# A change to a kernel

A Trainium2 kernel in raw Bass. Each change is traced through the code before it is run; then its result is given, and at the end why.

## The inputs

From the reference program:

~~~python
kernel_name = 'mk_audio_tower_d1_tok_audfeat512_r4_4b8731'
~~~

The reference program's inputs, by name, type and shape:

~~~text
x: float32 [32, 375, 128]
L0_tok_W: float32 [128, 128]
L0_tok_b: float32 [128]
L0_attn_Wu: float32 [384, 128]
L0_attn_bu: float32 [384]
L0_attn_Wv: float32 [384, 128]
L0_attn_bv: float32 [384]
L0_attn_Wo: float32 [128, 384]
L0_attn_bo: float32 [128]
L0_attn_Wp: float32 [128, 1]
L0_attn_bp: float32 [128]
L0_attn_Wl: float32 [3, 128, 128]
L0_attn_bl: float32 [3, 128]
L0_attn_Wr: float32 [384, 128]
L0_attn_br: float32 [384]
L0_ffn_Wg: float32 [128, 8]
L0_ffn_bg: float32 [8]
L0_ffn_W1: float32 [8, 128, 512]
L0_ffn_b1: float32 [8, 512]
L0_ffn_W2: float32 [8, 512, 128]
L0_ffn_b2: float32 [8, 128]
~~~

## The kernel

This version passes the check below. Parts that the changes do not touch are left out, as marked.

~~~python
from contextlib import ExitStack
import concourse.bass as bass
from concourse import mybir
F32 = mybir.dt.float32
F32R = mybir.dt.float32r
I32 = mybir.dt.int32
U32 = mybir.dt.uint32
ALU = mybir.AluOpType
ACT = mybir.ActivationFunctionType
P = 128
B, L, D = 32, 375, 128
K = 128
LO = L - K + 1
HALF = LO // 2
NB = 2
TOK = NB * LO
T = B // NB
PAIRS = T // 2
CH = 384
MC = CH // P
NE, FF = 8, 512
FC = FF // P
# ... lines 23 to 29 stand in the diff
def build(nc, x, feat, mats, cols, rows, b1, w1, w2, out):
    h_dram = nc.dram_tensor("h_dram", [T, P, TOK], F32).ap()
    xn_dram = nc.dram_tensor("xn_dram", [T, P, 2, TOK], F32).ap()
    u_dram = nc.dram_tensor("u_dram", [T, P, MC, TOK], F32).ap()
    lag_dram = nc.dram_tensor("lag_dram", [CH, LAGS], F32).ap()
    o_dram = nc.dram_tensor("o_dram", [CH, B, LO], F32).ap()
    comb_dram = nc.dram_tensor("comb_dram", [2, NE * GROUPS, HALF], F32).ap()
    with ExitStack() as ctx:
        def sem(name):
            return ctx.enter_context(nc.semaphore(name))
        def in_sbuf(stack):
            return lambda name, shape, dt=F32: stack.enter_context(nc.sbuf_tensor(name, shape, dt))
        bank = [ctx.enter_context(nc.psum_tensor(f"bank{i}", [P, 512], F32)) for i in range(8)]
        sb = in_sbuf(ctx)
# ... lines 44 to 46 left out
        centre = sb("centre", [P, P])
        mean_mat = sb("mean_mat", [P, P])
        ident = sb("ident", [P, P])
        row_mean = sb("row_mean", [1, P])
        eps_col = sb("eps_col", [P, 1])
# ... lines 52 to 75 stand in the diff
        ee = [fb(f"ee{s}", [P, NB, LO - 1]) for s in range(2)]
        sc = [fb(f"sc{s}", [P, NB, L]) for s in range(2)]
        ht = [fb(f"ht{s}", [P, TOK]) for s in range(2)]
        sq1 = [fb(f"sq1{s}", [P, TOK]) for s in range(2)]
        lnv1 = [fb(f"lnv1{s}", [P, TOK]) for s in range(2)]
        y01 = [fb(f"y01{s}", [P, TOK]) for s in range(2)]
        ys1 = [fb(f"ys1{s}", [P, TOK]) for s in range(2)]
        nt1 = [fb(f"nt1{s}", [P, TOK]) for s in range(2)]
        xn1 = [fb(f"xn1{s}", [P, TOK]) for s in range(2)]
        hl1 = [fb(f"hl1{s}", [P, 2, TOK], F32R) for s in range(2)]
        first.close()
        second = ExitStack()
# ... lines 88 to 105 stand in the diff
        h2 = [sb(f"h2{s}", [P, TOK]) for s in range(2)]
        sq2 = sb("sq2", [P, TOK])
        lnv2 = sb("lnv2", [P, TOK])
        y02 = sb("y02", [P, TOK])
        ys2 = sb("ys2", [P, TOK])
        nt2 = sb("nt2", [P, TOK])
        xn2 = sb("xn2", [P, TOK])
        hl3 = [sb(f"hl3{s}", [P, 2, TOK], F32R) for s in range(2)]
# ... lines 114 to 118 left out
        gap = sb("gap", [HALF, GROUPS])
        ed = sb("ed", [HALF, GROUPS])
        es = sb("es", [HALF, GROUPS])
        pr = sb("pr", [HALF, 2, GROUPS])
        oh = sb("oh", [HALF, 2, GROUPS, NE])
# ... lines 124 to 129 stand in the diff
        scaled = [sb(f"scaled{r}", [P, TOK]) for r in range(2)]
        acc = [sb(f"acc{s}", [P, TOK]) for s in range(2)]
        mats_in, cols_in, feat_in = sem("mats_in"), sem("cols_in"), sem("feat_in")
        consts = sem("consts")
        iota_done = sem("iota_done")
        z_done, tau_done, coef_steps = sem("z_done"), sem("tau_done"), sem("coef_steps")
        fold_mm, fold_hi, fold_lo = sem("fold_mm"), sem("fold_hi"), sem("fold_lo")
        lag_h, lag_sq, lag_ms, lag_rms = sem("lag_h"), sem("lag_sq"), sem("lag_ms"), sem("lag_rms")
        lag_add, lag_inv, lag_g, lag_mm = sem("lag_add"), sem("lag_inv"), sem("lag_g"), sem("lag_mm")
        lag_out, lag_stored = sem("lag_out"), sem("lag_stored")
        x_in = [sem(f"x_in{s}") for s in range(2)]
        conv_steps, conv_done = sem("conv_steps"), sem("conv_done")
        h_done, xc_done, sq_done, var_done = sem("h_done"), sem("xc_done"), sem("sq_done"), sem("var_done")
        ln_done, y0_done, ys_done = sem("ln_done"), sem("y0_done"), sem("ys_done")
        nt_done, w_done, xn_done = sem("nt_done"), sem("w_done"), sem("xn_done")
        hi_done, lo_done = sem("hi_done"), sem("lo_done")
        stored1 = [sem(f"stored1{s}") for s in range(2)]
        xn_in = [sem(f"xn_in{s}") for s in range(2)]
        uv_mm, uv_act = sem("uv_mm"), sem("uv_act")
# ... lines 149 to 158 stand in the diff
        nt2_done, w2s, xn2_done, hi2, lo2 = (sem(n) for n in ("nt2_done", "w2s", "xn2_done", "hi2", "lo2"))
        gate_mm, gate_steps, gap_exp, comb_done, combT, cT_done = (
            sem(n) for n in ("gate_mm", "gate_steps", "gap_exp", "comb_done", "combT", "cT_done"))
        comb_stored = [sem(f"comb_stored{s}") for s in range(2)]
        cb_in = [sem(f"cb_in{s}") for s in range(2)]
# ... lines 164 to 170 stand in the diff
            return col_sb[:, c:c + 1]
        block = ctx.enter_context(nc.Block())
        @block.sync
        def _(sp):
# ... lines 175 to 181 stand in the diff
            sp.dma_start(featT[:], feat).then_inc(feat_in, 16)
            for s in range(2):
                sp.dma_start(xt[s][:], x[:, NB * s:NB * s + NB, :]).then_inc(x_in[s], 16)
            sp.wait_ge(lag_out, MC)
            sp.dma_start(lag_dram.rearrange("(m p) n -> p m n", p=P), lag_sb[:]).then_inc(lag_stored, 16)
            def tokens(i, more):
                for s in range(2):
                    t = 2 * i + s
                    if more:
                        sp.wait_ge(conv_done, 2 * t + 2)
                        sp.dma_start(xt[s][:], x[:, bass.ds(NB * (t + 2), NB), :]).then_inc(x_in[s], 16)
                for s in range(2):
                    t = 2 * i + s
                    sp.wait_ge(h_done, H_CR + 2 * t + 2)
                    sp.dma_start(h_dram[bass.ds(t, 1)].rearrange("a p n -> (a p) n"), ht[s][:]).then_inc(stored1[s], 16)
                    sp.wait_ge(hi_done, t + 1)
                    sp.wait_ge(lo_done, t + 1)
                    sp.dma_start(xn_dram[bass.ds(t, 1)].rearrange("a p k n -> (a p) k n"), hl1[s][:].bitcast(F32)).then_inc(stored1[s], 16)
# ... lines 200 to 202 left out
            for s in range(2):
                sp.wait_ge(stored1[s], ST_CR + 32 * PAIRS)
            for s in range(2):
                sp.dma_start(hl2[s][:].bitcast(F32), xn_dram[s]).then_inc(xn_in[s], 16)
            def project(i, more):
                for s in range(2):
                    t = 2 * i + s
                    sp.wait_ge(uv_act, UV_CR + 7 * t + 3)
                    sp.dma_start(u_dram[bass.ds(t, 1)].rearrange("a p m n -> (a p) m n"), ut[s][:]).then_inc(u_stored[s], 16)
                    if more:
                        sp.wait_ge(uv_mm, 7 * t + 7)
                        sp.dma_start(hl2[s][:].bitcast(F32), xn_dram[bass.ds(t + 2, 1)].rearrange("a p k n -> (a p) k n")
                                     ).then_inc(xn_in[s], 16)
            with sp.Fori(0, PAIRS - 1) as i:
                project(i, True)
# ... lines 218 to 255 stand in the diff
                    sp.dma_start(oo[s][:, c].rearrange("p (b l) -> p b l", b=NB),
                                 o_dram[P * c:P * c + P, bass.ds(NB * t, NB), :]).then_inc(uoh_in[s], 16)
                sp.dma_start(hh[s][:], h_dram[bass.ds(t, 1)].rearrange("a p n -> (a p) n")).then_inc(uoh_in[s], 16)
            def spread_comb(t, s, i):
                if not (isinstance(t, int) and t < 2):
# ... lines 261 to 263 left out
                sp.wait_ge(comb_stored[s], 16 * i + 16)
                flat = bass.AP(comb_dram.tensor, comb_dram.offset + s * NE * TOK, [[0, P], [1, NE * TOK]])
# ... lines 266 to 271 stand in the diff
                    t = 2 * i + s
                    if load:
# ... lines 274 to 285 left out
            for s in range(2):
                sp.wait_ge(out_stored[s], 16 * PAIRS)
        @block.gpsimd
        def _(pool):
            pool.memset(mean_mat[:], 1.0 / D).then_inc(consts, 1)
            pool.memset(row_mean[:], 1.0 / D).then_inc(consts, 1)
            pool.memset(centre[:], -1.0 / D).then_inc(consts, 1)
            pool.memset(ident[:], 0.0).then_inc(consts, 1)
            pool.wait_ge(consts, 4)
            pool.affine_select(out=centre[:], in_=centre[:], compare_op=ALU.not_equal, fill=1.0 - 1.0 / D,
                               base=0, pattern=[[-1, P]], channel_multiplier=1).then_inc(consts, 1)
            pool.affine_select(out=ident[:], in_=ident[:], compare_op=ALU.not_equal, fill=1.0,
                               base=0, pattern=[[-1, P]], channel_multiplier=1).then_inc(consts, 1)
            pool.iota(idx_i[:], pattern=[[-1, LAGS]], base=LO - 1, channel_multiplier=0).then_inc(iota_done, 1)
# ... lines 300 to 318 stand in the diff
                        if not first:
                            pool.wait_ge(out_stored[s], 16 * i)
                        src = h2[s]
                    else:
# ... lines 323 to 336 stand in the diff
                pe.matmul(ps, w_hi_, a_hi, start=start, stop=False)
                pe.matmul(ps, w_hi_, a_lo, start=False, stop=False)
                return pe.matmul(ps, w_lo_, a_hi, start=False, stop=stop)
            pe.wait_ge(mats_in, 16)
            pe.wait_ge(feat_in, 16)
            pe.matmul(bank[0][:, 0:B], m(M_TOK, P), featT[:], start=True, stop=True).then_inc(z_done, 1)
# ... lines 343 to 349 left out
            for layer in range(4):
                pe.wait_ge(lag_sq, layer + 1)
                pe.matmul(bank[3][:, 0:LAGS], mean_mat[:], r_sq[:], start=True, stop=True).then_inc(lag_ms, 1)
# ... lines 353 to 376 left out
            pe.wait_ge(xn_done, XN_CR + T)
            pe.wait_ge(lag_out, MC)
            def project(i):
                for s in range(2):
# ... lines 381 to 383 left out
                    for c in range(MC):
                        pe.wait_ge(uv_act, 7 * t + c + 1)
                        split_product(bank[c][:, 0:TOK], uvg_hi[:, P * c:P * c + P], uvg_lo[:, P * c:P * c + P],
                                      hi, lo, True, True).then_inc(uv_mm, 1)
                    for q in range(GROUPS):
# ... lines 389 to 391 left out
                        pe.matmul(ps, th, uvg_hi[:, CH:2 * CH], start=True, stop=False)
                        pe.matmul(ps, th, uvg_lo[:, CH:2 * CH], start=False, stop=False)
                        pe.matmul(ps, tl, uvg_hi[:, CH:2 * CH], start=False, stop=True).then_inc(uv_mm, 1)
            with pe.Fori(0, PAIRS) as i:
# ... lines 396 to 427 stand in the diff
                    pe.wait_ge(cT_done, t)
                for c in range(MC):
                    mm = pe.matmul(ATT[:, 0:TOK], m(M_O + P * c, P), uu[s][:, c], start=c == 0, stop=c == MC - 1)
                mm.then_inc(att_done, 1)
            def prep_xc(t, s):
                pe.wait_ge(h2_done, t + 1)
                if not (isinstance(t, int) and t < 1):
                    pe.wait_ge(xn2_done, t)
# ... lines 436 to 442 stand in the diff
                gh, gl = uvg_hi[:, 2 * CH:UVG], uvg_lo[:, 2 * CH:UVG]
                for q in range(GROUPS):
                    th = hl3[s][:, 0, HALF * q:HALF * q + HALF]
                    tl = hl3[s][:, 1, HALF * q:HALF * q + HALF]
# ... lines 447 to 450 left out
                mm.then_inc(gate_mm, 1)
            def prep_turn(t):
# ... lines 453 to 459 stand in the diff
                if f == 0 and not (isinstance(t, int) and t == 0 and e < 2):
                    pe.wait_ge(scaled_done, NE * t + e - 1)
                w = slice(P * f, P * f + P)
# ... lines 463 to 508 stand in the diff
            act.activation(coef[:, 0], bank[0][:, 0:B], ACT.Sigmoid, bias=tok_bias[:], scale=0.1).then_inc(tau_done, 1)
            HU = UVG // 2
            for k in range(2):
                act.wait_ge(fold_mm, k + 1)
                act.activation(uvg_hi[:, k * HU:(k + 1) * HU], bank[1 + k][:, 0:HU], ACT.Copy).then_inc(fold_hi, 1)
            act.wait_ge(iota_done, 3)
            act.activation(r_h[:], idx_f[:], ACT.Identity, bias=col(C_BP), scale=col(C_WP)).then_inc(lag_h, 1)
            for layer in range(4):
                act.wait_ge(lag_h, layer + 1)
                act.activation(r_sq[:], r_h[:], ACT.Square).then_inc(lag_sq, 1)
                act.wait_ge(lag_ms, layer + 1)
                act.activation(r_rms[:], bank[3][:, 0:LAGS], ACT.Sqrt).then_inc(lag_rms, 1)
                if layer < 3:
                    act.wait_ge(lag_mm, layer + 1)
                    act.activation(r_h[:], bank[4][:, 0:LAGS], ACT.Identity, bias=col(C_BL + layer)).then_inc(lag_h, 1)
# ... lines 524 to 528 left out
            def norm1(i):
                for s in range(2):
                    t = 2 * i + s
                    act.wait_ge(conv_done, 2 * t + 2)
                    act.wait_ge(stored1[s], 32 * i + ST_CR)
                    for b in range(NB):
                        act.activation(ht[s][:, LO * b:LO * b + LO], sc[s][:, b, K - 1:L], ACT.Copy,
                                       scale=tn[s][:, 2, b:b + 1]).then_inc(h_done, 1)
# ... lines 537 to 540 left out
                for s in range(2):
# ... lines 542 to 544 left out
                    act.activation(lnv1[s][:], bank[2 + s][:, 0:TOK], ACT.Ln, bias=eps_col[:]).then_inc(ln_done, 1)
                    act.wait_ge(ln_done, t + 1)
                    act.activation(y01[s][:], lnv1[s][:], ACT.Exp, scale=-0.5).then_inc(y0_done, 1)
                    act.wait_ge(y0_done, t + 1)
                    act.activation(ys1[s][:], y01[s][:], ACT.Square).then_inc(ys_done, 1)
                for s in range(2):
                    t = 2 * i + s
                    act.wait_ge(xn_done, XN_CR + t + 1)
                    act.activation(hl1[s][:, 0], xn1[s][:], ACT.Copy, bias=1.0).then_inc(hi_done, 1)
            with act.Fori(0, PAIRS) as i:
                norm1(i)
            def project(i):
                for s in range(2):
                    t = 2 * i + s
                    act.wait_ge(u_stored[s], 16 * i + DMA_CR)
                    for c in range(MC):
                        act.wait_ge(uv_mm, 7 * t + c + 1)
                        act.activation(ut[s][:, c], bank[c][:, 0:TOK], ACT.Silu).then_inc(uv_act, 1)
                    for q in range(GROUPS):
                        act.wait_ge(uv_mm, 7 * t + 4 + q)
                        act.activation(V[:, q % 2, :, bass.ds(NB * t + q // 2, 1)].rearrange("p c a -> p (c a)"),
                                       bank[3 + q][0:HALF, 0:CH], ACT.Silu).then_inc(uv_act, 1)
# ... lines 567 to 592 stand in the diff
                act.activation(y02[:], lnv2[:], ACT.Exp, scale=-0.5).then_inc(y0s, 1)
                act.wait_ge(y0s, t + 1)
                act.activation(ys2[:], y02[:], ACT.Square).then_inc(yss, 1)
            def prep_hi(t, s):
                act.wait_ge(xn2_done, t + 1)
                if not (isinstance(t, int) and t < 2):
                    act.wait_ge(up_mm, NE * FC * (t - 1))
                act.activation(hl3[s][:, 0], xn2[:], ACT.Copy, bias=1.0).then_inc(hi2, 1)
            def prep_exp(t):
                act.wait_ge(gate_steps, 2 * t + 2)
                act.activation(ed[:], gap[:], ACT.Exp).then_inc(gap_exp, 1)
# ... lines 604 to 614 stand in the diff
                    j = NE * FC * t + k
# ... lines 616 to 622 stand in the diff
            prep_exp(0)
            tile(0, 0, True)
            tile(1, 1, True)
            with act.Fori(1, PAIRS - 1) as i:
                for s in range(2):
                    tile(2 * i + s, s, True)
            tile(T - 2, 0, True)
            tile(T - 1, 1, False)
# ... lines 631 to 637 stand in the diff
            dve.wait_ge(iota_done, 2)
            dve.tensor_copy(idx_f[:], idx_i[:]).then_inc(iota_done, 1)
            dve.tensor_copy(iota_e[0:P], iota_i[:])
            n = 1
            def step(ins):
                nonlocal n
                n += 1
                ins.then_inc(coef_steps, 1)
# ... lines 646 to 656 left out
            for k in range(2):
                dve.wait_ge(fold_hi, k + 1)
                dve.tensor_tensor(uvg_lo[:, k * HU:(k + 1) * HU], bank[1 + k][:, 0:HU],
                                  uvg_hi[:, k * HU:(k + 1) * HU].bitcast(F32), ALU.subtract).then_inc(fold_lo, 1)
            for layer in range(4):
                dve.wait_ge(lag_rms, layer + 1)
                dve.tensor_scalar(r_rms[:], r_rms[:], 1e-8, None, ALU.add).then_inc(lag_add, 1)
# ... lines 664 to 667 left out
            def conv(i):
                for s in range(2):
# ... lines 670 to 673 left out
                    for b in range(NB):
# ... lines 675 to 678 left out
                        dve.tensor_tensor_scan(sc[s][:, b, 0:K], tn[s][:, 0, b:b + 1].to_broadcast([P, K]),
                                               xt[s][:, b, 0:K], 0.0, ALU.mult, ALU.add).then_inc(conv_steps, 1)
# ... lines 681 to 685 left out
            def norm1(i):
# ... lines 687 to 697 left out
                for s in range(2):
                    t = 2 * i + s
                    dve.wait_ge(hi_done, t + 1)
                    dve.scalar_tensor_tensor(hl1[s][:, 1], xn1[s][:], 1.0, hl1[s][:, 0].bitcast(F32),
                                             ALU.add, ALU.subtract).then_inc(lo_done, 1)
            conv(0)
            with dve.Fori(1, PAIRS) as i:
                conv(i)
# ... lines 706 to 725 stand in the diff
                if not (isinstance(t, int) and t < 2):
# ... lines 727 to 737 stand in the diff
                dve.scalar_tensor_tensor(xn2[:], XC[:, 0:TOK], -0.5, nt2[:], ALU.mult, ALU.mult).then_inc(xn2_done, 1)
            def prep_lo(t, s):
                dve.wait_ge(hi2, t + 1)
                dve.scalar_tensor_tensor(hl3[s][:, 1], xn2[:], 1.0, hl3[s][:, 0].bitcast(F32), ALU.add, ALU.subtract
                                         ).then_inc(lo2, 1)
            G_A = 2
            route_steps, top_steps = sem("route_steps"), sem("top_steps")
            def prep_top(t):
                dve.wait_ge(gate_mm, t + 1)
                dve.tensor_copy(lg[:], ATT[0:HALF, 0:NE * GROUPS].rearrange("p (g e) -> p g e", e=NE)
                                ).then_inc(gate_steps, 1)
                dve.wait_ge(gate_steps, G_A * t + 1)
# ... lines 750 to 755 stand in the diff
                    dve.max_index(topi[:, g], top[:, g], lg[:, g]).then_inc(top_steps, 1)
                dve.tensor_tensor(gap[:], top[:, :, 1], top[:, :, 0], ALU.subtract).then_inc(gate_steps, 1)
            def prep_comb(t):
# ... lines 759 to 764 left out
                dve.tensor_scalar(es[:], ed[:], 1.0, None, ALU.add).then_inc(route_steps, 1)
# ... lines 766 to 768 left out
                dve.tensor_tensor(pr[:, 1], ed[:], pr[:, 0], ALU.mult).then_inc(route_steps, 1)
                for j in range(2):
                    dve.tensor_tensor(oh[:, j], iota_e[0:HALF], bc(topf[:, :, j]), ALU.is_equal).then_inc(route_steps, 1)
                dve.wait_ge(route_steps, S * t + 6)
                for j in range(2):
                    dve.tensor_tensor(oh[:, j], oh[:, j], bc(pr[:, j]), ALU.mult).then_inc(route_steps, 1)
# ... lines 775 to 777 left out
                dve.tensor_tensor(comb[:].rearrange("p e g -> p g e"), oh[:, 0], oh[:, 1], ALU.add).then_inc(comb_done, 1)
            def prep_turn(t):
                dve.wait_ge(combT, t + 1)
                dve.tensor_copy(cT[:], ATT[0:NE * GROUPS, 64:64 + HALF]).then_inc(cT_done, 1)
            def scale(t, e, s, i):
                dve.wait_ge(down_mm, NE * FC * t + FC * e + FC)
# ... lines 784 to 830 stand in the diff
    from concourse.bass_utils import run_bass_kernel_spmd as run
    a = {k: np.asarray(v) for k, v in inputs.items()}
# ... lines 833 to 857 left out
~~~

## The check

Each version is built for the chip and then run in the instruction-level simulator with its race detector on. The run must end, and the outputs must be finite and agree with the reference within bounds. A version can fail by a data race, a semaphore race, a deadlock, NaN or inf, wrong values, a read of memory that it has not written, or a refusal by the build. The simulator fills memory that was never written with NaN and refuses most reads of bytes that still belong to an earlier tile.

## Change 1, to the kernel above

~~~diff
--- before.py
+++ after.py
@@ -23,7 +23,11 @@
 GROUPS = TOK // HALF
 LN_EPS = 1e-5
 SKEW = LO + HALF
-LAGS = 2 * LO
+LAGS = 512
+Q = 64
+QG = 4
+GR = CH // QG
+IT, GI = NE, GR // NE
 M_TOK, M_L0, M_R, M_UVG, M_O, M_END = 0, 128, 512, 896, 1672, 2056
 UVG = 2 * CH + NE
 C_TOKB, C_WP, C_BP, C_BL, C_BR, C_BO, C_B2, C_END = 0, 1, 2, 3, 6, 9, 10, 18
@@ -52,24 +56,29 @@
         iota_e = sb("iota_e", [P, GROUPS, NE])
         uvg_hi = sb("uvg_hi", [P, UVG], F32R)
         uvg_lo = sb("uvg_lo", [P, UVG], F32R)
+        lag_stack = ExitStack()
+        lb = in_sbuf(lag_stack)
+        idx_i = lb("idx_i", [P, LAGS], I32)
+        idx_f = lb("idx_f", [P, LAGS])
+        r_h = lb("r_h", [P, LAGS])
+        r_sq = lb("r_sq", [P, LAGS])
+        r_rms = lb("r_rms", [P, LAGS])
+        r_inv = lb("r_inv", [P, LAGS])
+        r_g = lb("r_g", [P, LAGS])
+        lag_sb = lb("lag_sb", [P, MC, LAGS])
+        featT = lb("featT", [P, B])
+        coef = lb("coef", [P, 3, B])
+        pw = lb("pw", [P, 8, B])
+        den = lb("den", [P, 7, B])
+        tok_bias = lb("tok_bias", [P, 1])
+        lag_stack.close()
+        w1_hi = sb("w1_hi", [P, NE, FF], F32R)
+        w1_lo = sb("w1_lo", [P, NE, FF], F32R)
         early = ExitStack()
         eb = in_sbuf(early)
         V = eb("V", [HALF, 2, CH, B])
-        featT = eb("featT", [P, B])
-        coef = eb("coef", [P, 3, B])
-        pw = eb("pw", [P, 8, B])
-        den = eb("den", [P, 7, B])
-        tok_bias = eb("tok_bias", [P, 1])
         first = ExitStack()
         fb = in_sbuf(first)
-        idx_i = fb("idx_i", [P, LAGS], I32)
-        idx_f = fb("idx_f", [P, LAGS])
-        r_h = fb("r_h", [P, LAGS])
-        r_sq = fb("r_sq", [P, LAGS])
-        r_rms = fb("r_rms", [P, LAGS])
-        r_inv = fb("r_inv", [P, LAGS])
-        r_g = fb("r_g", [P, LAGS])
-        lag_sb = fb("lag_sb", [P, MC, LAGS])
         iota_i = fb("iota_i", [P, GROUPS, NE], I32)
         xt = [fb(f"xt{s}", [P, NB, L]) for s in range(2)]
         tn = [fb(f"tn{s}", [P, 3, NB]) for s in range(2)]
@@ -88,18 +97,19 @@
         gb = in_sbuf(second)
         hl2 = [gb(f"hl2{s}", [P, 2, TOK], F32R) for s in range(2)]
         ut = [gb(f"ut{s}", [P, MC, TOK]) for s in range(2)]
+        second.close()
+        third = ExitStack()
+        hb = in_sbuf(third)
         TR = 4
-        skew = [gb(f"skew{r}", [HALF, 4, SKEW]) for r in range(TR)]
-        ot = [gb(f"ot{s}", [P, 4, LO]) for s in range(2)]
-        vst = [gb(f"vst{s}", [HALF, 2, 16, B]) for s in range(2)]
-        second.close()
+        skew = [hb(f"skew{r}", [P, QG, Q + Q + SKEW]) for r in range(TR)]
+        ot = [hb(f"ot{q}", [P, 4, LO]) for q in range(3)]
+        vst = [hb(f"vst{q}", [HALF, 2, 16, B]) for q in range(3)]
+        w1_raw = hb("w1_raw", [P, FF])
+        b1_raw = hb("b1_raw", [1, FF])
+        third.close()
         early.close()
-        w1_hi = sb("w1_hi", [P, NE, FF], F32R)
-        w1_lo = sb("w1_lo", [P, NE, FF], F32R)
         w2_hi = sb("w2_hi", [P, NE, FF], F32R)
         w2_lo = sb("w2_lo", [P, NE, FF], F32R)
-        wst = [sb(f"wst{s}", [P, FF]) for s in range(4)]
-        bst = [sb(f"bst{s}", [1, FF]) for s in range(2)]
         uu = [sb(f"uu{s}", [P, MC, TOK]) for s in range(2)]
         oo = [sb(f"oo{s}", [P, MC, TOK]) for s in range(2)]
         hh = [sb(f"hh{s}", [P, TOK]) for s in range(2)]
@@ -124,6 +134,9 @@
         comb = sb("comb", [HALF, NE, GROUPS])
         cT = sb("cT", [NE * GROUPS, HALF])
         cb = [sb(f"cb{s}", [P, NE, TOK]) for s in range(2)]
+        staging = ExitStack()
+        w2_raw = [in_sbuf(staging)(f"w2_raw{k}", [P, FF]) for k in range(2)]
+        staging.close()
         NR = 4
         hid_hi = [sb(f"hid_hi{r}", [P, TOK], F32R) for r in range(NR)]
         hid_lo = [sb(f"hid_lo{r}", [P, TOK], F32R) for r in range(NR)]
@@ -149,10 +162,11 @@
         u_stored = [sem(f"u_stored{s}") for s in range(2)]
         skew_in = [sem(f"skew_in{r}") for r in range(TR)]
         v_staged = sem("v_staged")
-        toep_mm, toep_a, toep_v = sem("toep_mm"), sem("toep_a"), sem("toep_v")
-        o_stored = [sem(f"o_stored{s}") for s in range(2)]
-        wst_in = [sem(f"wst_in{s}") for s in range(4)]
-        w1_mm, w_hi, w_lo = sem("w1_mm"), sem("w_hi"), sem("w_lo")
+        toep_mm, toep_out, skew_ready = sem("toep_mm"), sem("toep_out"), sem("skew_ready")
+        o_stored = [sem(f"o_stored{q}") for q in range(3)]
+        w1_in, w1_mm, w1_hi_done, w1_lo_done = (sem(n) for n in ("w1_in", "w1_mm", "w1_hi_done", "w1_lo_done"))
+        w2_in = [sem(f"w2_in{k}") for k in range(2)]
+        w2_hi_done, w2_lo_done = sem("w2_hi_done"), sem("w2_lo_done")
         uoh_in = [sem(f"uoh_in{s}") for s in range(2)]
         y_done, att_done, h2_done = sem("y_done"), sem("att_done"), sem("h2_done")
         xc2, sq2_done, var2, ln2, y0s, yss = (sem(n) for n in ("xc2", "sq2_done", "var2", "ln2", "y0s", "yss"))
@@ -164,7 +178,7 @@
         up_mm, hid_h, hid_l, down_mm = sem("up_mm"), sem("hid_h"), sem("hid_l"), sem("down_mm")
         scaled_done, added = sem("scaled_done"), sem("added")
         out_stored = [sem(f"out_stored{s}") for s in range(2)]
-        H_CR, XN_CR, UV_CR, EV_CR, ST_CR, DMA_CR = 4, 2, 7, 2, 32, 16
+        H_CR, XN_CR, UV_CR, EV_CR, W_CR, ST_CR, DMA_CR = 4, 2, 7, 4, 1, 32, 16
         def m(a, n):
             return mat_sb[:, a:a + n]
         def col(c):
@@ -175,7 +189,8 @@
             for s in range(2):
                 sp.sem_inc(stored1[s], ST_CR)
                 sp.sem_inc(u_stored[s], DMA_CR)
-                sp.sem_inc(o_stored[s], DMA_CR)
+            for q in range(3):
+                sp.sem_inc(o_stored[q], DMA_CR)
             sp.dma_start(mat_sb[:], mats).then_inc(mats_in, 16)
             sp.dma_start(col_sb[:], cols).then_inc(cols_in, 16)
             sp.dma_start(row_sb[:], rows).then_inc(cols_in, 16)
@@ -218,38 +233,39 @@
             project(PAIRS - 1, False)
             sp.wait_ge(lag_stored, 16)
             def load_skew(g, r):
-                c0 = 4 * g
-                src = bass.AP(lag_dram.tensor, lag_dram.offset + c0 * LAGS, [[1, HALF], [LAGS, 4], [1, SKEW]])
-                sp.dma_start(skew[r][:], src).then_inc(skew_in[r], 16)
-            o_groups = o_dram.rearrange("(n q c) b l -> n (c b) q l", q=4, c=4)
+                width = SKEW + Q
+                dst = skew[r][0:Q, :, Q:Q + width] if r % 2 == 0 else skew[r][Q:P, :, 0:width]
+                src = bass.AP(lag_dram.tensor, lag_dram.offset + QG * g * LAGS, [[1, Q], [LAGS, QG], [1, width]])
+                sp.dma_start(dst, src).then_inc(skew_in[r], 16)
+            def load_w1(e):
+                sp.dma_start(w1_raw[:], w1[:, bass.ds(e, 1)].rearrange("p a n -> p (a n)")).then_inc(w1_in, 16)
+                sp.dma_start(b1_raw[:], b1[bass.ds(e, 1), :]).then_inc(w1_in, 16)
+            o_groups = o_dram.rearrange("(n q c) b l -> n (c b) q l", q=4, c=QG)
+            for s in range(2):
+                sp.wait_ge(u_stored[s], DMA_CR + 16 * PAIRS)
             for r in range(TR):
                 load_skew(r, r)
+            load_w1(0)
             def toeplitz(i, more):
-                for k in range(2):
+                for q in range(3):
                     for r in range(TR):
-                        if more or k == 0:
-                            g = 8 * i + 4 * k + r
+                        if more or q < 2:
+                            g = GI * i + 4 * q + r
                             sp.wait_ge(toep_mm, g + 1)
                             load_skew(g + TR, r)
-                    sp.wait_ge(toep_a, 4 * i + 2 * k + 2 + EV_CR)
-                    sp.wait_ge(toep_v, 4 * i + 2 * k + 2 + EV_CR)
-                    sp.dma_start(o_groups[bass.ds(2 * i + k, 1)].rearrange("a p q l -> (a p) q l"), ot[k][:]
-                                 ).then_inc(o_stored[k], 16)
-            with sp.Fori(0, 11) as i:
+                    sp.wait_ge(toep_out, EV_CR + GI * i + 4 * q + 4)
+                    sp.dma_start(o_groups[bass.ds(3 * i + q, 1)].rearrange("a p q l -> (a p) q l"), ot[q][:]
+                                 ).then_inc(o_stored[q], 16)
+                if more:
+                    sp.wait_ge(w1_mm, i + 1)
+                    load_w1(i + 1)
+            with sp.Fori(0, IT - 1) as i:
                 toeplitz(i, True)
-            toeplitz(11, False)
+            toeplitz(IT - 1, False)
             for k in range(2):
-                sp.wait_ge(o_stored[k], DMA_CR + 16 * 12)
-            for s in range(2):
-                sp.wait_ge(u_stored[s], DMA_CR + 16 * PAIRS)
-            for e in range(NE):
-                for k, w in enumerate((w1, w2)):
-                    s = 2 * (e % 2) + k
-                    if e >= 2:
-                        sp.wait_ge(w_lo, 2 * (e - 2) + k + 1)
-                    sp.dma_start(wst[s][:], w[:, e]).then_inc(wst_in[s], 16)
-                    if k == 0:
-                        sp.dma_start(bst[e % 2][:], b1[e:e + 1, :]).then_inc(wst_in[s], 16)
+                sp.dma_start(w2_raw[k][:], w2[:, k]).then_inc(w2_in[k], 16)
+            for q in range(3):
+                sp.wait_ge(o_stored[q], DMA_CR + 16 * IT)
             def load_uoh(t, s):
                 sp.dma_start(uu[s][:], u_dram[bass.ds(t, 1)].rearrange("a p m n -> (a p) m n")).then_inc(uoh_in[s], 16)
                 for c in range(MC):
@@ -266,6 +282,9 @@
                 sp.dma_start(cb[s][:].rearrange("p e n -> p (e n)"), flat).then_inc(cb_in[s], 16)
             load_uoh(0, 0)
             load_uoh(1, 1)
+            for e in range(2, NE):
+                sp.wait_ge(w2_lo_done, e - 1)
+                sp.dma_start(w2_raw[e % 2][:], w2[:, e]).then_inc(w2_in[e % 2], 16)
             spread_comb(0, 0, 0)
             def tiles(i, prep_last, load):
                 for s in range(2):
@@ -300,19 +319,17 @@
             pool.iota(iota_i[:], pattern=[[0, GROUPS], [1, NE]], base=0, channel_multiplier=0).then_inc(iota_done, 1)
             pool.wait_ge(uv_act, UV_CR + 7 * T)
             def stage_v(i, first):
-                for k in range(2):
+                for q in range(3):
                     if not first:
-                        pool.wait_ge(toep_mm, 8 * i + 4 * k - 4)
-                    pool.tensor_copy(vst[k][:], V[:, :, bass.ds(32 * i + 16 * k, 16), :]).then_inc(v_staged, 1)
+                        pool.wait_ge(toep_mm, GI * i + 4 * q + 4 - GI)
+                    pool.tensor_copy(vst[q][:], V[:, :, bass.ds(48 * i + 16 * q, 16), :]).then_inc(v_staged, 1)
             stage_v(0, True)
-            with pool.Fori(1, 12) as i:
+            with pool.Fori(1, IT) as i:
                 stage_v(i, False)
             def gated(t, s, i):
                 pool.wait_ge(uoh_in[s], 80 * (i + 1))
                 pool.tensor_tensor(uu[s][:], uu[s][:], oo[s][:], ALU.mult).then_inc(y_done, 1)
-            def experts(t, s, i, prep, first):
-                if prep:
-                    gated(t + 1, 1 - s, i if s == 0 else i + 1)
+            def experts(t, s, i, more, first):
                 for e in range(NE):
                     pool.wait_ge(scaled_done, NE * t + e + 1)
                     if e == 0:
@@ -323,14 +340,17 @@
                         pool.wait_ge(added, NE * t + e)
                         src = acc[s]
                     pool.tensor_tensor(acc[s][:], src[:], scaled[e % 2][:], ALU.add).then_inc(added, 1)
+                    if e == 4 and more:
+                        gated(t + 2, s, i + 1)
             gated(0, 0, 0)
+            gated(1, 1, 0)
             for s in range(2):
                 experts(s, s, 0, True, True)
             with pool.Fori(1, PAIRS - 1) as i:
                 for s in range(2):
                     experts(2 * i + s, s, i, True, False)
             for s in range(2):
-                experts(T - 2 + s, s, PAIRS - 1, s == 0, False)
+                experts(T - 2 + s, s, PAIRS - 1, False, False)
         @block.tensor
         def _(pe):
             def split_product(ps, w_hi_, w_lo_, a_hi, a_lo, start, stop):
@@ -396,32 +416,29 @@
                 project(i)
             pe.wait_ge(uv_act, UV_CR + 7 * T)
             def toeplitz(i):
-                for r in range(8):
-                    pe.wait_ge(skew_in[r % TR], 32 * i + 16 * (r // TR) + 16)
-                    pe.wait_ge(toep_a if r % 2 == 0 else toep_v, 4 * i + r // 2 + 1)
+                for r in range(GI):
+                    if r == GI // 2:
+                        pe.wait_ge(w1_in, 32 * i + 32)
+                        pe.wait_ge(w1_lo_done, i + W_CR)
+                        pe.matmul(bank[4][:], centre[:], w1_raw[:], start=True, stop=False)
+                        pe.matmul(bank[4][:], row_mean[:], b1_raw[:], start=False, stop=True).then_inc(w1_mm, 1)
+                    pe.wait_ge(skew_ready, GI * i + r + 1)
+                    pe.wait_ge(toep_out, GI * i + r + 1)
+                    if r % 4 == 0:
+                        pe.wait_ge(v_staged, 3 * i + r // 4 + 1)
                     ps = bank[r % 4]
-                    if r % 4 == 0:
-                        pe.wait_ge(v_staged, 2 * i + r // 4 + 1)
                     for k in range(2):
-                        for c in range(4):
+                        for c in range(QG):
                             mm = pe.matmul(ps[32 * c:32 * c + 32, 0:LO],
-                                           vst[r // 4][:, k, 4 * (r % 4) + c, :],
-                                           skew[r % TR][:, c, HALF * k:HALF * k + LO],
+                                           vst[r // 4][:, k, QG * (r % 4) + c, :],
+                                           skew[r % TR][0:HALF, c, Q + HALF * k:Q + HALF * k + LO],
                                            start=k == 0, stop=k == 1, skip_group_check=True)
                     mm.then_inc(toep_mm, 1)
-            with pe.Fori(0, 12) as i:
+            with pe.Fori(0, IT) as i:
                 toeplitz(i)
-            pe.wait_ge(toep_a, EV_CR + 48)
-            pe.wait_ge(toep_v, EV_CR + 48)
-            for e in range(NE):
-                pe.wait_ge(wst_in[2 * (e % 2)], 32 * (e // 2) + 32)
-                if e >= 2:
-                    pe.wait_ge(w_lo, 2 * e - 3)
-                pe.matmul(bank[e % 2][:], centre[:], wst[2 * (e % 2)][:], start=True, stop=False)
-                pe.matmul(bank[e % 2][:], row_mean[:], bst[e % 2][:],
-                          start=False, stop=True).then_inc(w1_mm, 1)
-            pe.wait_ge(w_lo, 2 * NE)
-            UP, DOWN, ATT, XC, VAR = (bank[0], bank[1], bank[2]), (bank[3], bank[4]), bank[5], bank[6], bank[7]
+            pe.wait_ge(toep_out, EV_CR + GR)
+            pe.wait_ge(w1_lo_done, W_CR + NE)
+            UP, DOWN, ATT, XC = bank[0:4], bank[4:6], bank[6], bank[7]
             def prep_att(t, s):
                 pe.wait_ge(y_done, t + 1)
                 if not (isinstance(t, int) and t < 1):
@@ -436,7 +453,7 @@
                 pe.matmul(XC[:, 0:TOK], centre[:], h2[s][:], start=True, stop=True).then_inc(xc2, 1)
             def prep_var(t):
                 pe.wait_ge(sq2_done, t + 1)
-                pe.matmul(VAR[:, 0:TOK], mean_mat[:], sq2[:], start=True, stop=True).then_inc(var2, 1)
+                pe.matmul(ATT[:, 0:TOK], mean_mat[:], sq2[:], start=True, stop=True).then_inc(var2, 1)
             def prep_gate(t, s):
                 pe.wait_ge(hi2, t + 1)
                 pe.wait_ge(lo2, t + 1)
@@ -453,7 +470,7 @@
                 pe.wait_ge(comb_done, t + 1)
                 pe.transpose(ATT[0:NE * GROUPS, 64:64 + HALF], comb[:].rearrange("p e g -> p (e g)"),
                              ident[0:HALF, 0:HALF]).then_inc(combT, 1)
-            def down(t, k, s):
+            def down(t, k):
                 e, f = k // FC, k % FC
                 j = NE * FC * t + k
                 pe.wait_ge(hid_l, j + 1)
@@ -463,46 +480,51 @@
                 mm = split_product(DOWN[e % 2][:, 0:TOK], w2_hi[:, e, w], w2_lo[:, e, w],
                                    hid_hi[k % NR][:], hid_lo[k % NR][:], f == 0, f == FC - 1)
                 mm.then_inc(down_mm, 1)
-            LAG = 2
-            def tile(t, s, prep):
-                for k in range(NE * FC + LAG):
+            def up(t, k, s):
+                e, f = k // FC, k % FC
+                if not (isinstance(t, int) and t == 0 and k < 4):
+                    pe.wait_ge(hid_l, NE * FC * t + k - 3)
+                split_product(UP[k % 4][:, 0:TOK], w1_hi[:, e, P * f:P * f + P], w1_lo[:, e, P * f:P * f + P],
+                              hl3[s][:, 0], hl3[s][:, 1], True, True).then_inc(up_mm, 1)
+            LAG = 3
+            def tile(t, s, prep=True, first=False):
+                for k in range(NE * FC):
                     if prep:
-                        if k == 4:
+                        if k == 1:
                             prep_att(t + 1, 1 - s)
-                        if k == 7:
+                        if k == 5:
                             prep_xc(t + 1, 1 - s)
-                        if k == 10:
+                        if k == 8:
                             prep_var(t + 1)
                         if k == 19:
                             prep_gate(t + 1, 1 - s)
-                        if k == 25:
+                        if k == 26:
                             prep_turn(t + 1)
-                    if k < NE * FC:
-                        e, f = k // FC, k % FC
-                        j = NE * FC * t + k
-                        if not (isinstance(t, int) and t == 0 and k < 3):
-                            pe.wait_ge(hid_l, j - 1 if k < 2 else j - 2)
-                        split_product(UP[k % 3][:, 0:TOK], w1_hi[:, e, P * f:P * f + P], w1_lo[:, e, P * f:P * f + P],
-                                      hl3[s][:, 0], hl3[s][:, 1], True, True).then_inc(up_mm, 1)
+                    up(t, k, s)
                     if k >= LAG:
-                        down(t, k - LAG, s)
+                        down(t, k - LAG)
+                    elif not first:
+                        down(t - 1, NE * FC + k - LAG)
             prep_att(0, 0)
             prep_xc(0, 0)
             prep_var(0)
             prep_gate(0, 0)
             prep_turn(0)
-            tile(0, 0, True)
-            tile(1, 1, True)
+            pe.wait_ge(w2_lo_done, NE)
+            tile(0, 0, first=True)
+            tile(1, 1)
             with pe.Fori(1, PAIRS - 1) as i:
                 for s in range(2):
-                    tile(2 * i + s, s, True)
-            tile(T - 2, 0, True)
-            tile(T - 1, 1, False)
+                    tile(2 * i + s, s)
+            tile(T - 2, 0)
+            tile(T - 1, 1, prep=False)
+            for k in range(NE * FC - LAG, NE * FC):
+                down(T - 1, k)
         @block.scalar
         def _(act):
             act.sem_inc(h_done, H_CR)
             act.sem_inc(uv_act, UV_CR)
-            act.sem_inc(toep_a, EV_CR)
+            act.sem_inc(toep_out, EV_CR)
             act.wait_ge(cols_in, 32)
             act.wait_ge(z_done, 1)
             act.wait_ge(coef_steps, 1)
@@ -567,26 +589,27 @@
             with act.Fori(0, PAIRS) as i:
                 project(i)
             def toeplitz(i):
-                for r in range(0, 8, 2):
+                for r in range(GI):
                     if r % 4 == 0:
                         act.wait_ge(o_stored[r // 4], 16 * i + DMA_CR)
-                    act.wait_ge(toep_mm, 8 * i + r + 1)
-                    act.activation(ot[r // 4][:, r % 4, ::-1], bank[r % 4][:, 0:LO], ACT.Copy).then_inc(toep_a, 1)
-            with act.Fori(0, 12) as i:
+                    act.wait_ge(toep_mm, GI * i + r + 1)
+                    act.activation(ot[r // 4][:, r % 4, ::-1], bank[r % 4][:, 0:LO], ACT.Copy).then_inc(toep_out, 1)
+                    if r == GI // 2:
+                        act.wait_ge(w1_mm, i + 1)
+                        act.activation(w1_hi[:, bass.ds(i, 1)].rearrange("p a n -> p (a n)"), bank[4][:], ACT.Copy
+                                       ).then_inc(w1_hi_done, 1)
+            with act.Fori(0, IT) as i:
                 toeplitz(i)
             for e in range(NE):
-                act.wait_ge(w1_mm, e + 1)
-                act.activation(w1_hi[:, e], bank[e % 2][:], ACT.Copy).then_inc(w_hi, 1)
-                s = 2 * (e % 2) + 1
-                act.wait_ge(wst_in[s], 16 * (e // 2) + 16)
-                act.activation(w2_hi[:, e], wst[s][:], ACT.Copy).then_inc(w_hi, 1)
-            ATT, XC, VAR = bank[5], bank[6], bank[7]
+                act.wait_ge(w2_in[e % 2], 16 * (e // 2) + 16)
+                act.activation(w2_hi[:, e], w2_raw[e % 2][:], ACT.Copy).then_inc(w2_hi_done, 1)
+            ATT, XC = bank[6], bank[7]
             def prep_sq(t):
                 act.wait_ge(xc2, t + 1)
                 act.activation(sq2[:], XC[:, 0:TOK], ACT.Square).then_inc(sq2_done, 1)
             def prep_rstd(t):
                 act.wait_ge(var2, t + 1)
-                act.activation(lnv2[:], VAR[:, 0:TOK], ACT.Ln, bias=eps_col[:]).then_inc(ln2, 1)
+                act.activation(lnv2[:], ATT[:, 0:TOK], ACT.Ln, bias=eps_col[:]).then_inc(ln2, 1)
                 act.wait_ge(ln2, t + 1)
                 if not (isinstance(t, int) and t < 1):
                     act.wait_ge(xn2_done, t)
@@ -604,11 +627,11 @@
             def tile(t, s, prep):
                 for k in range(NE * FC):
                     if prep:
+                        if k == 6:
+                            prep_sq(t + 1)
                         if k == 9:
-                            prep_sq(t + 1)
-                        if k == 12:
                             prep_rstd(t + 1)
-                        if k == 17:
+                        if k == 16:
                             prep_hi(t + 1, 1 - s)
                         if k == 23:
                             prep_exp(t + 1)
@@ -616,7 +639,7 @@
                     act.wait_ge(up_mm, j + 1)
                     if not (isinstance(t, int) and t == 0 and k < NR):
                         act.wait_ge(down_mm, j - NR + 1)
-                    act.activation(hid_hi[k % NR][:], bank[k % 3][:, 0:TOK], ACT.Relu).then_inc(hid_h, 1)
+                    act.activation(hid_hi[k % NR][:], bank[k % 4][:, 0:TOK], ACT.Relu).then_inc(hid_h, 1)
             prep_sq(0)
             prep_rstd(0)
             prep_hi(0, 0)
@@ -631,7 +654,7 @@
         @block.vector
         def _(dve):
             dve.sem_inc(xn_done, XN_CR)
-            dve.sem_inc(toep_v, EV_CR)
+            dve.sem_inc(w1_lo_done, W_CR)
             dve.memset(eps_col[:], LN_EPS)
             dve.wait_ge(cols_in, 32)
             dve.tensor_scalar(tok_bias[:], col(C_TOKB), 0.1, -3.0, ALU.mult, ALU.add).then_inc(coef_steps, 1)
@@ -706,20 +729,27 @@
                 norm1(i - 1)
             norm1(PAIRS - 1)
             def toeplitz(i):
-                for r in range(1, 8, 2):
-                    if r % 4 == 1:
-                        dve.wait_ge(o_stored[r // 4], 16 * i + DMA_CR)
-                    dve.wait_ge(toep_mm, 8 * i + r + 1)
-                    dve.tensor_copy(ot[r // 4][:, r % 4, ::-1], bank[r % 4][:, 0:LO]).then_inc(toep_v, 1)
-            with dve.Fori(0, 12) as i:
+                for r in range(GI):
+                    b = skew[r % TR]
+                    dve.wait_ge(skew_in[r % TR], 16 * (3 * i + r // TR) + 16)
+                    if r % 2 == 0:
+                        ins = dve.tensor_copy(b[Q:P, :, Q:Q + SKEW], b[0:Q, :, 2 * Q:2 * Q + SKEW])
+                    else:
+                        ins = dve.tensor_copy(b[0:Q, :, Q:Q + SKEW], b[Q:P, :, 0:SKEW])
+                    ins.then_inc(skew_ready, 1)
+                    if r == GI // 2 + 2:
+                        dve.wait_ge(w1_hi_done, i + 1)
+                        w = bass.ds(i, 1)
+                        dve.tensor_tensor(w1_lo[:, w].rearrange("p a n -> p (a n)"), bank[4][:],
+                                          w1_hi[:, w].rearrange("p a n -> p (a n)").bitcast(F32), ALU.subtract
+                                          ).then_inc(w1_lo_done, 1)
+            with dve.Fori(0, IT) as i:
                 toeplitz(i)
-            for e in range(NE):
-                dve.wait_ge(w_hi, 2 * e + 1)
-                dve.tensor_tensor(w1_lo[:, e], bank[e % 2][:], w1_hi[:, e].bitcast(F32), ALU.subtract).then_inc(w_lo, 1)
-                dve.wait_ge(w_hi, 2 * e + 2)
-                dve.tensor_tensor(w2_lo[:, e], wst[2 * (e % 2) + 1][:], w2_hi[:, e].bitcast(F32), ALU.subtract
-                                  ).then_inc(w_lo, 1)
-            ATT, XC, VAR = bank[5], bank[6], bank[7]
+            def split_w2(e):
+                dve.wait_ge(w2_hi_done, e + 1)
+                dve.tensor_tensor(w2_lo[:, e], w2_raw[e % 2][:], w2_hi[:, e].bitcast(F32), ALU.subtract
+                                  ).then_inc(w2_lo_done, 1)
+            ATT, XC = bank[6], bank[7]
             def prep_h2(t, s, i):
                 dve.wait_ge(att_done, t + 1)
                 dve.wait_ge(uoh_in[s], 80 * (i + 1))
@@ -727,11 +757,13 @@
                     dve.wait_ge(added, NE * (t - 2) + 1)
                 dve.scalar_tensor_tensor(h2[s][:], ATT[:, 0:TOK], col(C_BO), hh[s][:], ALU.add, ALU.add
                                          ).then_inc(h2_done, 1)
-            def prep_xn(t):
+            def prep_nt(t):
                 dve.wait_ge(yss, t + 1)
-                dve.scalar_tensor_tensor(nt2[:], VAR[:, 0:TOK], LN_EPS, ys2[:], ALU.add, ALU.mult).then_inc(nt2_done, 1)
+                dve.scalar_tensor_tensor(nt2[:], ATT[:, 0:TOK], LN_EPS, ys2[:], ALU.add, ALU.mult).then_inc(nt2_done, 1)
+            def prep_w(t):
                 dve.wait_ge(nt2_done, t + 1)
                 dve.scalar_tensor_tensor(nt2[:], nt2[:], -3.0, y02[:], ALU.add, ALU.mult).then_inc(w2s, 1)
+            def prep_xn(t):
                 dve.wait_ge(w2s, t + 1)
                 if not (isinstance(t, int) and t < 1):
                     dve.wait_ge(lo2, t)
@@ -750,6 +782,7 @@
                 dve.memset(turn[:], 0.0)
                 for g in range(GROUPS):
                     dve.max(top[:, g], lg[:, g]).then_inc(top_steps, 1)
+            def prep_index(t):
                 dve.wait_ge(top_steps, 8 * t + GROUPS)
                 dve.memset(turn[:], 0.0)
                 for g in range(GROUPS):
@@ -784,47 +817,65 @@
                 dve.wait_ge(cb_in[s], 16 * i + 16)
                 if not (isinstance(t, int) and t == 0 and e < 2):
                     dve.wait_ge(added, NE * t + e - 1)
-                dve.scalar_tensor_tensor(scaled[e % 2][:], bank[3 + e % 2][:, 0:TOK], col(C_B2 + e), cb[s][:, e],
+                dve.scalar_tensor_tensor(scaled[e % 2][:], bank[4 + e % 2][:, 0:TOK], col(C_B2 + e), cb[s][:, e],
                                          ALU.add, ALU.mult).then_inc(scaled_done, 1)
-            def tile(t, s, i, prep):
-                for k in range(NE * FC + 4):
+            def tile(t, s, i, prep=True, first=False):
+                for k in range(NE * FC):
                     if prep:
-                        if k == 6:
+                        if k == 3:
                             prep_h2(t + 1, 1 - s, i if s == 0 else i + 1)
+                        if k == 12:
+                            prep_nt(t + 1)
+                        if k == 13:
+                            prep_w(t + 1)
                         if k == 14:
                             prep_xn(t + 1)
                         if k == 17:
                             prep_lo(t + 1, 1 - s)
+                        if k == 20:
+                            prep_top(t + 1)
                         if k == 21:
-                            prep_top(t + 1)
+                            prep_index(t + 1)
                         if k == 24:
                             prep_comb(t + 1)
                         if k == 28:
                             dve.wait_ge(comb_stored[s], 16 * i + 16)
                             prep_turn(t + 1)
-                    if k < NE * FC:
-                        j = NE * FC * t + k
-                        dve.wait_ge(hid_h, j + 1)
-                        if not (isinstance(t, int) and t == 0 and k < NR):
-                            dve.wait_ge(down_mm, j - NR + 1)
-                        dve.scalar_tensor_tensor(hid_lo[k % NR][:], bank[k % 3][:, 0:TOK], 0.0,
-                                                 hid_hi[k % NR][:].bitcast(F32), ALU.max, ALU.subtract
-                                                 ).then_inc(hid_l, 1)
-                    if k >= 4 and k % FC == 3 and k // FC >= 1:
-                        scale(t, k // FC - 1, s, i)
+                    j = NE * FC * t + k
+                    dve.wait_ge(hid_h, j + 1)
+                    if not (isinstance(t, int) and t == 0 and k < NR):
+                        dve.wait_ge(down_mm, j - NR + 1)
+                    dve.scalar_tensor_tensor(hid_lo[k % NR][:], bank[k % 4][:, 0:TOK], 0.0,
+                                             hid_hi[k % NR][:].bitcast(F32), ALU.max, ALU.subtract
+                                             ).then_inc(hid_l, 1)
+                    if k % FC == 3:
+                        if k > 4:
+                            scale(t, k // FC - 1, s, i)
+                        elif not first:
+                            scale(t - 1, NE - 1, 1 - s, i if s == 1 else i - 1)
+            for e in range(3):
+                split_w2(e)
             prep_h2(0, 0, 0)
+            for e in range(3, 6):
+                split_w2(e)
+            prep_nt(0)
+            prep_w(0)
             prep_xn(0)
+            split_w2(6)
             prep_lo(0, 0)
+            split_w2(7)
             prep_top(0)
+            prep_index(0)
             prep_comb(0)
             prep_turn(0)
-            tile(0, 0, 0, True)
-            tile(1, 1, 0, True)
+            tile(0, 0, 0, first=True)
+            tile(1, 1, 0)
             with dve.Fori(1, PAIRS - 1) as i:
                 for s in range(2):
-                    tile(2 * i + s, s, i, True)
-            tile(T - 2, 0, PAIRS - 1, True)
-            tile(T - 1, 1, PAIRS - 1, False)
+                    tile(2 * i + s, s, i)
+            tile(T - 2, 0, PAIRS - 1)
+            tile(T - 1, 1, PAIRS - 1, prep=False)
+            scale(T - 1, NE - 1, 1, PAIRS - 1)
 def kernel(**inputs):
     import numpy as np
     import concourse.bacc as bacc
~~~

### Trace

1. The diff in order.
- LAGS goes from 496 to 512; Q, QG, GR=96, IT=8 and GI=12 are new.
- Lag buffers, featT, coef, pw and den move into `lag_stack`, under w1_hi/w1_lo.
- skew, ot, vst, w1_raw and b1_raw go into a `third` stack opened after `second.close()`; w2_raw is aliased with hid_*.
- Semaphores become toep_out, skew_ready, w1_*, w2_* and three o_stored.
- SP: half skew loads, load_w1, u_stored waits moved ahead of the loads, w2 loads.
- Pool: three vst slots, and gated two tiles ahead.
- PE: 12 groups per trip with the w1 matmul at r=6; UP has 4 banks, DOWN is 4-5, ATT is 6, XC is 7; the down products lag by 3 across tiles.
- ACT evacuates every group; DVE finishes the skew tiles and splits w1/w2; prep stages are re-timed.

2. LAGS and skew contents. LO=248, HALF=124, SKEW=372, width=436. The source reaches lag 63+435=498, below 512. For even r, row p column 64+j holds lag[p+j]; the copy gives row 64+p the value `b[0:Q, :, 2Q+j]` = lag[p+64+j], as needed. For odd r, row 64+p column x holds lag[p+x], so column 64+j is lag[p+64+j], and rows 0-63 receive lag[p+j]. The matmul reads columns 64 to 436 on rows 0-123, all written. `bank[4][:, 0:LAGS]` is exactly 2 KiB. Contents are right.

3. Skew slots. Group g=12i+r uses slot r%4, load number 3i+r//4, so `16 * (3 * i + r // TR) + 16` matches. At i=0, r=4 the wait is 32; at i=7, r=11 it is 384, the 24th load. The reload waits `toep_mm, g + 1`, and that matmul itself waited skew_ready, so both the DVE copy and the PE reads precede it. Last load: i=7, q=1, r=3 gives g=91, loading 95. No slot race inside the loop.

4. Evacuation. PE waits toep_out ≥ g+1; with the credit 4 that means group g-4 is read. ot[q] waits o_stored 16i+16, the previous store. SP's last wait is 4+84+8+4=100, matching 4+96. The vst wait for i=1, q=0 is toep_mm 4, the four groups that used slot 0. V channels end at 48·7+32+16=384. Closed.

5. w1. `w1_in` at 32i+32 is the full total of both DMAs, and load i+1 waits w1_mm i+1. Bank 4 is rewritten only after w1_lo_done i+1 with credit 1. ACT reads bank 4 at r=6, DVE at r=8 after w1_hi_done. DVE's r=8 copy needs toep_mm for group 4 only, so no cycle forms.

6. Lag aliases. The lag stack holds about 22.9 KB under 32768 B of w1 tiles. Could w1_hi overwrite lag_sb during its store? SP waits `lag_stored, 16` before load_w1(0), and ACT reaches the write only through w1_in and w1_mm. coef and pw feed the convolution phase, which precedes project. Closed.

7. Layout of the later stacks, from the end of V (98304 B from the early base):
- second: hl2[0] at 0-3968, hl2[1] at 3968-7936, ut[0] and ut[1] to 19840.
- third, opened at the same point: skew[0] at 0-8000 (4·500·4), skew[1] to 16000, skew[2] to 24000.
Formerly skew followed ut inside `second`. Now skew[0] covers hl2[0] and hl2[1], while skew[1] and skew[2] cover ut.

8. Space. V 98304 + skew 32000 + ot 11904 + vst 12288 + w1_raw 2048 + b1_raw 2048 = 158592. With w1 tiles 32768 and visible constants plus mat_sb and col_sb estimated at about 16.7 KB, about 208.1 KB stands before row_sb. The Trainium skill's page "SBUF — State Buffer" gives about 208 KiB = 212992 B usable. row_sb's declaration is left out, so nothing refuses on the printed lines.

9. Is ut free when skew is loaded? SP waits `u_stored[s], DMA_CR + 16 * PAIRS` for both s, 16+128=144. Both final ut stores are complete, and those followed the ACT writes. ut is closed.

10. Is hl2 free when `load_skew(0, 0)` is issued? Its readers are PE's project matmuls. T=16, PAIRS=8. SP's last trip is `project(PAIRS - 1, False)`: for t=15 it waits `uv_act, UV_CR + 7 * t + 3` = 7+105+3 = 115, issues the ut[1] store, and skips the `uv_mm, 7 * t + 7` wait because more is False. Value 115 means 108 activations done: tile 15's three c products. PE then still has `for q in range(GROUPS)` to run for t=15, raising uv_mm from 108 to 112, with th and tl as operands. The lines defining th and tl are omitted, but this loop's hi/lo data can only be the hl2[1] token halves SP loads for it.

11. Does another wait cover those four groups? `lag_stored, 16` belongs to the early lag phase. The u_stored waits descend from uv_act 115 only. The V activations that would prove the q products finished give 116-119, and SP does not wait for them before the four skew loads. PE, Pool and ACT have `7 * T`-type waits or their own order, but those hold back their own queues, not SP's. Toeplitz waits come after the initial loads.

12. Byte test. load_skew(0,0) writes rows 0-63, each c at bytes 2000c+256 to 2000c+2000. c=2 gives 4256-6000 and c=3 gives 6256-8000, both within hl2[1] at 3968-7936. PE reads hl2[1] on all 128 partitions, both halves. The DMA write and PE reads share bytes with no edge. If the write lands early, V would also be wrong, yet the missing order exists on every schedule.

13. w2_raw and hid. w2_raw lies over the third-stack skew region; SP has waited toep_out 100 first. hid_hi reuses it only after PE's `w2_lo_done, NE`. w2_hi lies over V, whose last Pool read precedes toep_mm. These close.

14. Expert tiles. The VAR product now writes ATT after prep_xc's h2_done wait; ACT and DVE read it before hi2 releases the gate product. UP reuse waits hid_l k-3, four banks back. DOWN's last group of tile t-1 is issued at k=0-2 and scaled at DVE k=3 with slot 1-s. For t=2, s=0 the index i-1=0 matches cb[1]'s first load. No cycle appears.

15. Forecast: steps 10 to 12 leave SP's first skew[0] load unordered with PE's final reads of hl2[1]. It is structural and met before every later phase; the unseen row_sb space is only a remote build risk. A data race is the expected first failure.

Verdict before the run: it fails with a data race (chance of passing: 10 in 100).

### Result

The version failed with a data race.

~~~text
RaceCondition: Single-core race (core 0)
WRITE(skew0) without proper synchronization with prior op READ(hl21) which is PE instruction #373, but this WRITE is only synchronized with PE instructions through #371. The current op is SDMA packets on HWDGE queue of SP (qSPDynamicHW) engines 0,1,2,3,4,5,6,7,8,9,10,11,12,13,14,15 (#85 on engine 0).
Prior Instruction I-1005 :  PE Matmult out=[dt.float32@bank3_set:[[512, 124], [1, 384]]] in=[dt.float32r@uvg_lo_set+384:[[776, 128], [1, 384]], dt.float32r@hl21_set:[[992, 128], [1, 124]]] start_tensor_calc=False stop_tensor_calc=False tile_size=(128, 128) tile_position=(0, 0) 
Current Instruction I-208 :  SP DMACopy wait:S[u_stored1]>=144 out=[dt.float32@skew0_set+64:[[2000, 64], [500, 4], [1, 436]]] in=[dt.float32@lag_dram_set:[[1, 64], [512, 4], [1, 436]]] queue=qSPDynamicHW mode=Copy oob_is_err=True cce_op=AluOpType.bypass single_packet=False ant_dge_precooked=False  update:S[skew_in0]+=16
~~~

## Trying a fix

Steps 10 to 12 found it: PE #373, in `bank3` with `uvg_lo`, reads `hl21`; the `skew0` load behind `u_stored1 >= 144` covers PE only through #371. SP must wait for the last q product; `uv_mm` at `7 * T`, before all four loads, supplies exactly that.

~~~diff
--- before.py
+++ after.py
@@ -244,4 +244,5 @@
             for s in range(2):
                 sp.wait_ge(u_stored[s], DMA_CR + 16 * PAIRS)
+            sp.wait_ge(uv_mm, 7 * T)
             for r in range(TR):
                 load_skew(r, r)
~~~

`uv_mm` ends at 7 * 16 = 112, so the wait is met only when every project matmul has completed. PE needs nothing from SP's skew loads to get there, so no cycle arises. No buffer or count changes. The remaining risk is a second fault in the re-timed expert tiles, where SP's left-out waits for `cb` and `uu` reloads likely still fit; that risk is moderate. Chance of passing: 80 in 100.

The patched version passed the check.

The pass confirms that a wait for the last project product closes the race and that the forecast's worry about the expert tiles did not come true; the patched version was not run on a chip. It cures the fault. Only `skew[0]` lies over `hl2`, so the other three skew loads and `load_w1(0)` give up a possible overlap with those products. Waiting on `uv_mm` in the last `project` trip would also serve.

## Why change 1 failed

The deciding rule, from the code and the message: a write to a reused byte must be ordered after every earlier read and write of that byte; here the order with its last reader was missing. Before the change `skew` stood behind `ut` in `second` and shared no byte with `hl2`. A chip has no edge either: the Trainium skill's page "DMA: Bandwidth & Descriptors" says that DMA engines do not wait on semaphores; the issuing sequencer does.

The trace in hindsight. The aliasing of step 7 and steps 10 and 11 decided it. Step 12 is false where it places 4256-6000 and 6256-8000 "both within hl2[1] at 3968-7936": the second run ends 64 bytes past `hl2[1]`, in `ut[0]`. The overlap stands. Step 10 inferred `th` and `tl` from left-out lines; the message's operand settles `th`, and `tl` stays inferred. Step 14 places DOWN's last group of tile t-1 at k=0-2, but with `LAG = 3` its f=0 product is issued at k=31 of tile t-1 and only the other three at k=0-2; nothing rests on this. Step 13's placement of w2_raw passes over left-out declarations, and step 8 left the row_sb space open; the failing version was built and simulated, which settles the space. The trace named no second fault, and the patched version showed none.

To carry over. When a buffer moves into a stack opened after another closes, list the last reads and writes of every old buffer under its bytes, and find what orders the new write after each. A wait on the store of one old buffer does not cover an engine still reading its neighbour, especially where a last trip skips the reader's wait.
